# A change to a kernel

A Trainium2 kernel in Tile for eight cores. Each change is traced through the code before it is run; then its result is given, and at the end why.

## The inputs

From the reference program:

~~~python
kernel_name = 'mk_conv_preact_d1_conv_nchw96_1f175a'
_drawn_inputs = setup_float32
def setup_float32(seed: int = 0):
    np.random.seed(seed)
    _w = jnp.asarray
    def _rec_inputs():
        import jax
        import jax.numpy as jnp
        _gk = jax.random.key(0)
        x = -0.0002221 + 1 * jax.random.normal(jax.random.fold_in(_gk, 1), (4, 96, 256, 256), jnp.float32)
        return x
    x = _rec_inputs()
    def _L0_conv_setup():
        import jax, jax.numpy as jnp
        import numpy as np
        from jax import lax
        DIM = 96
        HID = int(DIM * 2.0)
        C2 = HID * 2
        P = 8
        B, H, W = (4, 256, 256)
        def _dwconv(x, w):
            return lax.conv_general_dilated(x, w, window_strides=(1, 1), padding='SAME', feature_group_count=x.shape[1], dimension_numbers=('NCHW', 'OIHW', 'NCHW'))
        key = jax.random.key(0)
        ks = jax.random.split(key, 7)
        x = jax.random.normal(ks[0], (B, DIM, H, W), dtype=jnp.float32)
        w_in = jax.random.normal(ks[1], (C2, DIM), dtype=jnp.float32) * (1.0 / np.sqrt(DIM))
        w_dw = jax.random.normal(ks[2], (C2, 1, 3, 3), dtype=jnp.float32) * (1.0 / 3.0)
        w_dw3 = jax.random.normal(ks[3], (HID, 1, 3, 3), dtype=jnp.float32) * (1.0 / 3.0)
        w_dw5 = jax.random.normal(ks[4], (HID, 1, 5, 5), dtype=jnp.float32) * (1.0 / 5.0)
        fft_filt = jnp.ones((C2, 1, 1, P, P // 2 + 1), dtype=jnp.float32)
        w_out = jax.random.normal(ks[5], (DIM, HID), dtype=jnp.float32) * (1.0 / np.sqrt(HID))
        return {'x': x, 'w_in': w_in, 'w_dw': w_dw, 'w_dw3': w_dw3, 'w_dw5': w_dw5, 'fft_filt': fft_filt, 'w_out': w_out}
    _L0_conv_all = _L0_conv_setup()
    _L0_conv_in = {k: v for k, v in _L0_conv_all.items() if k in ('w_in', 'w_dw', 'w_dw3', 'w_dw5', 'fft_filt', 'w_out', )}
    del _L0_conv_all
    return {
        "x": x,
        "L0_conv_w_in": _L0_conv_in["w_in"],
        "L0_conv_w_dw": _L0_conv_in["w_dw"],
        "L0_conv_w_dw3": _L0_conv_in["w_dw3"],
        "L0_conv_w_dw5": _L0_conv_in["w_dw5"],
        "L0_conv_fft_filt": _L0_conv_in["fft_filt"],
        "L0_conv_w_out": _L0_conv_in["w_out"],
    }
def setup_float32(seed=0):
    import zlib
    import numpy as np
    out = dict(_drawn_inputs(seed))
    spreads = {'L0_conv_fft_filt': (1.0, 0.2)}
    factors = {}
    for name, (base, spread) in spreads.items():
        noise = np.random.default_rng([zlib.crc32(name.encode()), seed]).standard_normal(out[name].shape)
        drawn = base * np.exp(spread * noise) if base else spread * noise
        out[name] = jnp.asarray(drawn.astype(out[name].dtype))
    for name, factor in factors.items():
        out[name] = (out[name] * factor).astype(out[name].dtype)
    return out
def setup_inputs():
    return {k: jnp.asarray(v).astype(jnp.bfloat16) for k, v in setup_float32(0).items()}
~~~

## The kernel

This version passes the check below. Parts that the changes do not touch are left out, as marked.

~~~python
import ml_dtypes
import numpy as np
def dft_basis():
    F=[];G=[]
    yy,xx=np.meshgrid(np.arange(8),np.arange(8),indexing='ij')
    seen=set()
    for ky in range(8):
        for kx in range(8):
            if (ky,kx) in seen: continue
            ny,nx=(-ky)%8,(-kx)%8
            seen.add((ky,kx)); seen.add((ny,nx))
            ph=2*np.pi*(ky*yy+kx*xx)/8
            if kx<=4: a=(ky,kx)
            else: a=(ny,nx)
            row=np.zeros((8,5))
            if a[1] in (0,4):
                row[a[0],a[1]]+=.5; row[(-a[0])%8,a[1]]+=.5
            else: row[a[0],a[1]]=1
            if (ky,kx)==(ny,nx):
                F.append(np.cos(ph).ravel()/8); G.append(row.ravel())
            else:
                F.append(np.cos(ph).ravel()*np.sqrt(2)/8); G.append(row.ravel())
                F.append(np.sin(ph).ravel()*np.sqrt(2)/8); G.append(row.ravel())
    return np.array(F),np.array(G)
F,SEL=dft_basis()
Fi=F.reshape(64,8,8)
def put(T,idx,h,r,c,v=1.0):
    T[idx,h*64:h*64+64]+=v*Fi[:,r,c]
def tabs():
    W0=np.zeros((128,49,128))
    for kx in range(2):
        for a in range(8):
            for b in range(8):
                col=kx*64+a*8+b
                for dr in range(-3,4):
                    for dc in range(-3,4):
                        r=4+a+dr; c=4+b+dc-8*kx
                        if 0<=r<16 and 0<=c<8: put(W0[col],(dr+3)*7+dc+3,r//8,r%8,c)
    top=np.zeros((32,105,128)); bot=np.zeros((32,105,128)); left=np.zeros((32,105,128)); right=np.zeros((32,105,128))
    for a in range(4):
        for b in range(8):
            for sr in range(-2,3):
                for ur in range(-1,2):
                    for dc in range(-3,4):
                        idx=((sr+2)*3+ur+1)*7+dc+3
                        c=4+b+dc
                        r=a+sr+ur
                        if a+sr>=0 and r>=0: put(top[a*8+b],idx,c//8,r,c%8)
                        r=4+a+sr+ur
                        if 4+a+sr<=7 and r<=7: put(bot[a*8+b],idx,c//8,r,c%8)
    for a in range(8):
        for b in range(4):
            for sc in range(-2,3):
                for uc in range(-1,2):
                    for dr in range(-3,4):
                        idx=((sc+2)*3+uc+1)*7+dr+3
                        r=4+a+dr
                        c=b+sc+uc
                        if b+sc>=0 and c>=0: put(left[a*4+b],idx,r//8,r%8,c)
                        c=4+b+sc+uc
                        if 4+b+sc<=7 and c<=7: put(right[a*4+b],idx,r//8,r%8,c)
    cor=np.zeros((4,16,225,128))
    for q in range(4):
        bt=q//2; rt=q%2
        for a in range(4):
            for b in range(4):
                ra=a+4*bt; cb=b+4*rt
                for sr in range(-2,3):
                    for sc in range(-2,3):
                        if not(0<=ra+sr<=7 and 0<=cb+sc<=7): continue
                        for ur in range(-1,2):
                            for uc in range(-1,2):
                                r=ra+sr+ur;c=cb+sc+uc
                                if 0<=r<=7 and 0<=c<=7:
                                    put(cor[q,a*4+b],((sr+2)*5+sc+2)*9+(ur+1)*3+uc+1,bt,r,c)
    return W0,top,bot,left,right,cor
def aggs():
    A49=np.zeros((225,49));AR=np.zeros((225,105));AC=np.zeros((225,105))
    E5=np.zeros((25,225));E9=np.zeros((9,225));E3=np.zeros((9,225))
    for sr in range(-2,3):
        for sc in range(-2,3):
            for ur in range(-1,2):
                for uc in range(-1,2):
                    t=((sr+2)*5+sc+2)*9+(ur+1)*3+uc+1
                    A49[t,(sr+ur+3)*7+sc+uc+3]=1
                    AR[t,((sr+2)*3+ur+1)*7+sc+uc+3]=1
                    AC[t,((sc+2)*3+uc+1)*7+sr+ur+3]=1
                    E5[(sr+2)*5+sc+2,t]=1
                    E9[(ur+1)*3+uc+1,t]=1
                    if abs(sr)<=1 and abs(sc)<=1: E3[(sr+1)*3+sc+1,t]=1
    return A49,AR,AC,E5,E9,E3
# ... lines 92 to 99 left out
BF = mybir.dt.bfloat16
F32 = mybir.dt.float32
I32 = mybir.dt.int32
ALU = mybir.AluOpType
ACTF = mybir.ActivationFunctionType
ET = mybir.EngineType
PSUM = bass.MemoryType.PSUM
AX = mybir.AxisListType
def input_shard_spec():
    return {
        "x": (("core_a", "core_b"), None, None, None),
        "L0_conv_w_dw3": ("hbm", None, None, None),
        "L0_conv_w_dw5": ("hbm", None, None, None),
    }
def _const(nc, arr, name):
    return nc.inline_tensor(np.ascontiguousarray(arr).astype(ml_dtypes.bfloat16), name=name)
def _route(arm, rank):
    base = arm.logical - arm.logical % 8
    phys = logical_to_physical_core_id(base + rank, arm.node_id_4, trn_type="TRN2")
    return PhysicalAddress.from_phys(phys, node_id=arm.node_id_4), phys
def _mask(arm, frm, to):
    base = arm.logical - arm.logical % 8
    phys = [logical_to_physical_core_id(base + r, arm.node_id_4, trn_type="TRN2") for r in (frm, to)]
    return get_dma_mask_from_physical(*phys)
def _count(arm, frm, to):
    return bin(_mask(arm, frm, to)).count("1")
def kernel(tc, ins, outs):
# ... lines 127 to 132 left out
    pid = nc.partition_id()
    hh = pid % 2
    bq = pid // 2
    kxq = pid // 4
    pq = bq % 2
    groups = [list(range(8))]
    T0, Ttop, Tbot, Tleft, Tright, Tcor = tabs()
    A49, AR, AC, E5, E9, E3 = aggs()
# ... lines 141 to 143 left out
    c_t0 = _const(nc, T0.transpose(1, 0, 2), "c_t0")
# ... lines 145 to 150 left out
    c_fbd = _const(nc, fbd, "c_fbd")
# ... lines 152 to 156 left out
    evn = [0]
    def evac(o, i):
        evn[0] += 1
        if evn[0] % 2:
            nc.scalar.copy(o, i)
        else:
            nc.vector.tensor_copy(o, i)
    with (
        tc.tile_pool(name="keep", bufs=1) as kp,
        tc.tile_pool(name="ps", bufs=1, space=PSUM) as pp,
        tc.tile_pool(name="dram", bufs=1, space=bass.MemoryType.DRAM) as dp,
    ):
        def bank(tag="m", bufs=4):
            return pp.tile([128, 512], F32, tag=tag, bufs=bufs, name=f"ps_{tag}")
        W0 = kp.tile([128, 4, 96, 64], BF, name="W0")
        wp = kp.tile([97, 3, 64], BF, name="wp")
        WO = [kp.tile([128, 3, 96], BF, name=f"WO{i}") for i in range(2)]
        FLR = kp.tile([96, 2, 256, 5], BF, name="FLR")
        landF = dp.tile([4, 96, 2048], BF, name="landF")
        setup = contextlib.ExitStack()
        up = setup.enter_context(tc.tile_pool(name="setup", bufs=1))
        Wf = up.tile([128, 4 * 192 * 48 + 16], BF, name="Wf")
        nc.gpsimd.memset(Wf[:, 4 * 192 * 48 :], 0.0)
        ident = up.tile([128, 128], BF, name="ident")
        nc.sync.dma_start(out=ident[:], in_=c_id[:, :])
        rs = up.tile([96, 1], F32, name="rs")
        xt = up.tile([97, 2, 32, 8, 8], BF, name="xt")
        xlr = up.tile([97, 2, 256, 8], BF, name="xlr")
        nc.vector.memset(xt[96:97], 1.0)
        nc.vector.memset(xlr[96:97], 1.0)
        nmean = up.tile([96, 1], F32, name="nmean")
        with tc.tile_pool(name="stat", bufs=1) as sp:
            cols = sp.tile([128, 2, 32], F32, name="cols")
            xs = [sp.tile([128, 12, 258], BF, name=f"xs{i}") for i in range(3)]
            for t in xs:
                nc.vector.memset(t[:, :, 256:258], 1.0)
            onesf = sp.tile([128, 128], F32, name="onesf")
            nc.vector.memset(onesf[:], 1.0)
            tmp = sp.tile([128, 2, 128], F32, name="tmp")
            wi = sp.tile([96, 2, 96], BF, name="wi")
            wd = sp.tile([96, 2, 9], BF, name="wd")
            ff = sp.tile([96, 2, 40], BF, name="ff")
# ... lines 199 to 206 left out
            w3 = sp.tile([96, 9], BF, name="w3")
            nc.scalar.dma_start(out=w3[:], in_=w_dw3[:, :, :, :].rearrange("c a i j -> c (a i j)"))
            w5 = sp.tile([96, 25], BF, name="w5")
            nc.scalar.dma_start(out=w5[:], in_=w_dw5[:, :, :, :].rearrange("c a i j -> c (a i j)"))
            e5 = sp.tile([25, 225], BF, name="e5")
            nc.scalar.dma_start(out=e5[:], in_=c_e5[:, :])
            e9 = sp.tile([9, 450], BF, name="e9")
            nc.scalar.dma_start(out=e9[:], in_=c_e9[:, :])
            sl = sp.tile([40, 128], BF, name="sl")
            nc.scalar.dma_start(out=sl[:], in_=c_sel[:, :])
            ag = [sp.tile([128, 259], BF, name="ag0"), sp.tile([97, 259], BF, name="ag1")]
            for t, (t0, tn) in enumerate(((0, 128), (128, 97))):
                nc.scalar.dma_start(out=ag[t][:], in_=c_ag[t0 : t0 + tn, :])
            fb = sp.tile([128, 128], BF, name="fb")
            nc.scalar.dma_start(out=fb[:], in_=c_fbd[:, :])
            for p in range(2):
                nc.scalar.dma_start(out=wi[:, p, :], in_=w_in[bass.ds(hh * 96 + 192 * p, 96), :])
            wo = sp.tile([96, 2, 96], BF, name="wo")
            nc.scalar.dma_start(out=wo[:, 0, :], in_=w_out[:, bass.ds(hh * 96, 96)])
            nc.scalar.dma_start(out=wo[:, 1, :], in_=w_out[:, bass.ds(96 - hh * 96, 96)])
            gs = sp.tile([96, 32], BF, name="gs")
# ... lines 228 to 259 left out
            st = sp.tile([128, 64], F32, name="st")
            nc.vector.tensor_copy(st[:], ps[:, 0:64])
            stp = up.tile([128, 64], F32, name="stp")
            with tc.collective(
                replica_groups=groups, shared_outs=[stp[:]], sems=1, alternate_barrier_sems=True
            ) as cc:
                for arm in tc.SwitchCoreId([ET.Pool], n=512):
# ... lines 267 to 271 left out
                    )
                    cc.wait_inc(cc.sems[0], _count(arm, rank ^ 1, rank), acquire=[stp[:]])
            nc.vector.tensor_tensor(st[:], st[:], stp[:], ALU.add)
            sel = sp.tile([96, 2, 32], F32, name="sel")
# ... lines 276 to 281 left out
            mom = sp.tile([96, 2], F32, name="mom")
# ... lines 283 to 285 left out
            msq = sp.tile([96, 1], F32, name="msq")
            nc.vector.tensor_tensor(msq[:], nmean[:], nmean[:], ALU.mult)
            var = sp.tile([96, 1], F32, name="var")
# ... lines 289 to 292 left out
            for p in range(2):
                ps = bank()
                nc.tensor.matmul(ps[0:96, 0:96], wi[:, p, :], ident[0:96, 0:96], start=True, stop=True)
                nc.vector.tensor_scalar(
# ... lines 297 to 299 left out
                    None,
                    ALU.mult,
                )
            mz = sp.tile([96, 128], BF, name="mz")
            nc.vector.memset(mz[:], 0.0)
            nc.vector.tensor_copy(mz[:, 96:97], nmean[:])
            ps = bank()
            nc.tensor.matmul(ps[:, 0:192], mz[:], wp[0:96].rearrange("q k c -> q (k c)"), start=True, stop=True)
            nc.vector.tensor_copy(wp[96:97].rearrange("q k c -> q (k c)"), ps[96:97, 0:192])
            gfl = sp.tile([128, 2, 96], F32, name="gfl")
            gfs = sp.tile([128, 96], F32, name="gfs")
            k49 = sp.tile([49, 2, 96], BF, name="k49")
            k49s = sp.tile([49, 96], BF, name="k49s")
            kRC = [sp.tile([105, 192], BF, name=f"kRC{i}") for i in range(2)]
            bpr = [sp.tile([128, 192], BF, name="bp0"), sp.tile([97, 192], BF, name="bp1")]
            wdT = sp.tile([9, 192], BF, name="wdT")
            ffT = sp.tile([40, 192], BF, name="ffT")
            w3T = sp.tile([9, 96], BF, name="w3T")
            w5T = sp.tile([25, 96], BF, name="w5T")
# ... lines 319 to 333 left out
            nc.tensor.matmul(ps[:, 0:192], sl[:], ffT[:], start=True, stop=True)
            nc.vector.tensor_copy(gfl[:].rearrange("p a c -> p (a c)"), ps[:, 0:192])
            nc.vector.tensor_copy(gfs[:].unsqueeze(1), gfl[:, bass.ds(pq, 1), :])
            for t, (t0, tn) in enumerate(((0, 128), (128, 97))):
# ... lines 338 to 342 left out
                s3 = sp.tile([128, 192], F32, name="s3")
                nc.vector.tensor_copy(s3[0:tn, :], p3[0:tn, 0:192])
                nc.vector.tensor_tensor(bpr[t][:], p5[0:tn, 0:192], s3[0:tn, :], ALU.mult)
            for dst, a0, an in ((k49[:].rearrange("t a c -> t (a c)"), 0, 49), (kRC[0][:], 49, 105), (kRC[1][:], 154, 105)):
                ps = bank()
                for t in range(2):
                    nc.tensor.matmul(ps[0:an, 0:192], ag[t][:, a0 : a0 + an], bpr[t][:], start=t == 0, stop=t == 1)
                nc.vector.tensor_copy(dst, ps[0:an, 0:192])
            nc.vector.tensor_copy(k49s[:].unsqueeze(1), k49[:, bass.ds(pq, 1), :])
            def build(n, nch, srcs, gf, dst):
                d = bank()
                for c in range(n):
                    for m, (tab, bas) in enumerate(srcs(c)):
                        nc.tensor.matmul(
                            d[:, nch * c : nch * c + nch], tab, bas, start=m == 0, stop=m == len(srcs(c)) - 1
                        )
                dg = sp.tile([128, 512], BF, name="dg", bufs=4)
                nc.vector.tensor_tensor(
                    dg[:, 0 : n * nch].rearrange("p (o c) -> p o c", o=n),
                    d[:, 0 : n * nch].rearrange("p (o c) -> p o c", o=n),
                    gf.unsqueeze(1).to_broadcast([128, n, nch]),
                    ALU.mult,
                )
                e = bank("c1", 4)
                nc.tensor.matmul(e[:, 0 : n * nch], fb[:], dg[:, 0 : n * nch], start=True, stop=True)
                nc.scalar.copy(
                    dst.rearrange("p a c o -> p a o c"),
                    e[:, 0 : n * nch].rearrange("p (o c) -> p o c", o=n).unsqueeze(1),
                )
            for c1 in range(0, 64, 20):
                nn = min(20, 64 - c1)
                t0t = sp.tile([49, 20, 128], BF, name="t0t", bufs=2)
                nc.sync.dma_start(out=t0t[:, 0:nn], in_=c_t0[:, bass.ds(64 * kxq + c1, nn), :])
                for c0 in range(0, nn, 5):
                    n = min(5, nn - c0)
                    build(
                        n,
                        96,
                        lambda c: [(t0t[:, c0 + c, :], k49s[:])],
                        gfs[:],
                        W0[:, bass.ds(bq, 1), :, c1 + c0 : c1 + c0 + n],
                    )
            def share(buf, view):
                with tc.collective(
                    replica_groups=groups, shared_outs=[buf], sems=1, alternate_barrier_sems=True
                ) as cc:
                    for arm in tc.SwitchCoreId([ET.Pool], n=512):
                        rank = arm.logical % 8
                        tot = 0
                        for d in range(1, 4):
                            peer = (rank + 2 * d) % 8
                            pa, ph = _route(arm, peer)
                            cc.remote_dma(
                                view(rank // 2),
                                view(rank // 2),
                                remote_sem=cc.sems[0],
                                pid=pa.pnc,
                                routing_id=pa.rid,
                                dma_engine_mask=_mask(arm, rank, peer),
                            )
                            tot += _count(arm, peer, rank)
                        cc.wait_inc(cc.sems[0], tot, acquire=[buf])
            share(W0[:], lambda b: W0[:, b].rearrange("p c o -> p (c o)"))
            Wf4 = Wf[:, 0 : 4 * 192 * 48].rearrange("p (a c o) -> p a c o", a=4, c=192)
            gfl2 = gfl[:].rearrange("p a c -> p (a c)")
            for sd in range(4):
                for c1 in (0, 16, 32):
                    if c1 < 32:
                        tef = sp.tile([105, 16, 128], BF, name="tef", bufs=2)
                        nc.sync.dma_start(out=tef[:], in_=c_te[sd, :, c1 : c1 + 16, :])
                    else:
                        tcf = [sp.tile([128, 16, 128], BF, name="tcf0"), sp.tile([97, 16, 128], BF, name="tcf1")]
                        for t, (t0, tn) in enumerate(((0, 128), (128, 97))):
                            nc.sync.dma_start(out=tcf[t][:], in_=c_tc[sd, t0 : t0 + tn])
                    for c0 in range(0, 16, 2):
                        build(
                            2,
                            192,
                            lambda c: [(tef[:, c0 + c, :], kRC[sd // 2][:])]
                            if c1 < 32
                            else [(tcf[t][:, c0 + c, :], bpr[t][:]) for t in range(2)],
                            gfl2,
                            Wf4[:, sd : sd + 1, :, c1 + c0 : c1 + c0 + 2],
                        )
            for e in range(2):
                xtr = sp.tile([96, 8, 256], BF, name="xtr", bufs=1)
                nc.sync.dma_start(out=xtr[:], in_=x[0, :, 248 * e : 248 * e + 8, :])
                nc.vector.tensor_copy(xlr[0:96, e, 0, 0:1], wp[0:96, 0, 0:1])
                nc.sync.dma_start(out=xlr[0:96, e], in_=x[0, :, :, 248 * e : 248 * e + 8])
                nc.vector.tensor_copy(
                    xt[0:96, e].rearrange("p j r c -> p r j c"), xtr[:].rearrange("p r (j c) -> p r j c", c=8)
                )
            for a in range(2):
                wo4 = sp.tile([96, 3, 4, 32], BF, name="wo4")
# ... lines 437 to 448 left out
        def gate(pool, p1, p2, dst, n):
            a = pool.tile([128, 512], BF, name="ga", bufs=2)
            nc.scalar.activation(a[:, 0:n], p1[:, 0:n], ACTF.Gelu)
            nc.vector.scalar_tensor_tensor(dst, p2[:, 0:n], 0.0, a[:, 0:n], ALU.max, ALU.mult)
        def gate2(pool, p1, p2, dst, n):
            a = pool.tile([128, 496], BF, name="ga", bufs=2)
            b = pool.tile([128, 496], BF, name="gb", bufs=2)
            nc.scalar.activation(a[:], p1[:, 0:n], ACTF.Gelu)
            nc.scalar.activation(b[:], p2[:, 0:n], ACTF.Relu)
            nc.vector.tensor_tensor(dst, a[:], b[:], ALU.mult)
        with tc.tile_pool(name="frame", bufs=1) as fp:
            GF = [[fp.tile([128, 31, 32], BF, name=f"GF{i}_{k}") for k in range(3)] for i in range(2)]
            for k in range(3):
                Yf = [fp.tile([128, 64, 32], BF, name=f"Yf{i}", bufs=1) for i in range(4)]
                for sd in range(4):
                    for j0 in range(0, 31, 8):
                        nj = min(8, 31 - j0)
                        ps = bank()
                        for jj in range(nj):
                            j = j0 + jj
                            if sd < 2:
                                stt = xt[:, sd, j : j + 2].rearrange("p h r c -> p (h r c)")
                            else:
                                stt = xlr[:, sd - 2, 8 * j : 8 * j + 16, :].rearrange("p r c -> p (r c)")
                            nc.tensor.matmul(ps[:, 64 * jj : 64 * jj + 64], stt, wp[:, k, :], start=True, stop=True)
                        evac(
                            Yf[sd][:, :, j0 : j0 + nj].rearrange("p c j -> p j c"),
                            ps[:, 0 : 64 * nj].rearrange("p (j c) -> p j c", c=64),
                        )
                for i in range(2):
                    PA = fp.tile([128, 32, 31], BF, name="PA", bufs=2)
                    for g in range(2):
                        b1 = [bank("c1", 4)[:, :], bank("c1", 4)[:, :]]
                        for v in range(2):
                            for c in range(16):
                                ch = 32 * g + 16 * v + c
                                for e in range(2):
                                    o0 = ((2 * i + e) * 192 + 96 * v + 32 * k + 16 * g + c) * 48
                                    nc.tensor.matmul(
                                        b1[v][64 * e : 64 * e + 64, 31 * c : 31 * c + 31],
                                        Wf[:, o0 : o0 + 64],
                                        Yf[2 * i + e][:, ch, 0:31],
                                        start=True,
                                        stop=True,
                                    )
                        gate(fp, b1[0], b1[1], PA[:, 16 * g : 16 * g + 16, :].rearrange("p c j -> p (c j)"), 496)
                    pf = PA[:].rearrange("p c j -> p (c j)")
                    nc.vector.tensor_scalar(pf, pf, 0.0, None, ALU.max)
                    nc.vector.transpose(GF[i][k][:], PA[:].rearrange("p c j -> p j c"))
            FP = fp.tile([96, 4096], BF, name="FP")
            FR = fp.tile([96, 4096], BF, name="FR")
            FPt = FP[:, 0:2048].rearrange("p (e r w) -> p e r w", e=2, r=4)
            FPl = FP[:, 2048:4096].rearrange("p (e r c) -> p e r c", e=2, c=4)
            nc.vector.memset(FPl[:, :, 0:8, :], 0.0)
# ... lines 503 to 538 left out
            with tc.collective(
                replica_groups=groups, shared_outs=[FR[:]], sems=1, alternate_barrier_sems=True
            ) as cc:
                for arm in tc.SwitchCoreId([ET.Pool], n=512):
# ... lines 543 to 545 left out
                    cc.remote_dma(
                        FR[:], FP[:], remote_sem=cc.sems[0], pid=pa.pnc, routing_id=pa.rid, dma_engine_mask=m
                    )
                    cc.wait_inc(cc.sems[0], _count(arm, rank ^ 1, rank), acquire=[FR[:]])
            FS = fp.tile([96, 2048], BF, name="FS")
# ... lines 551 to 562 left out
            nc.vector.tensor_tensor(FS[:], FS[:], FP[:, 0:2048], ALU.add)
            nc.vector.tensor_tensor(FS[:], FS[:], FR[:, 0:2048], ALU.add)
            with tc.collective(
                replica_groups=groups, shared_outs=[landF[:]], sems=1, alternate_barrier_sems=True
            ) as cc:
                for arm in tc.SwitchCoreId([ET.Pool, ET.SP], n=512):
                    rank = arm.logical % 8
                    if rank == 0:
                        cc.wait_entry_barrier(synchronizes=[])
                        cc.wait_inc(cc.sems[0], sum(_count(arm, r, 0) for r in (2, 4, 6)), acquire=[landF[:]])
                        for b in range(4):
                            for e, r0 in ((0, 252), (1, 0)):
                                src = FS[:] if b == 0 else landF[b]
                                nc.sync.dma_start(
                                    out=out[b, :, r0 : r0 + 4, :].rearrange("c r w -> c (r w)"),
                                    in_=src[:, 1024 * e : 1024 * e + 1024],
                                )
                    elif rank % 2:
                        cc.wait_entry_barrier(synchronizes=[])
                    else:
                        pa, ph = _route(arm, 0)
                        cc.remote_dma(
                            landF[rank // 2],
                            FS[:],
                            remote_sem=cc.sems[0],
                            pid=pa.pnc,
                            routing_id=pa.rid,
# ... lines 590 to 592 left out
        with tc.tile_pool(name="main", bufs=1) as mp:
            land = [dp.tile([8, 96, 4096], BF, name=f"land{g}") for g in range(8)]
            OG = [mp.tile([128, 62, 32], BF, name=f"OG{k}") for k in range(3)]
            SG = [mp.tile([128, 62, 32], BF, name=f"SG{k}") for k in range(3)]
            RG = [mp.tile([128, 62, 32], BF, name=f"RG{k}") for k in range(3)]
            ca = mp.tile([128, 64, 32], BF, name="ca")
            cb = mp.tile([128, 32, 32], BF, name="cb")
# ... lines 600 to 602 left out
            xtile = [mp.tile([97, 32, 16, 8], BF, name=f"xm{i}") for i in range(4)]
            for t in xtile:
                nc.scalar.dma_start(out=t[96:97].rearrange("p j r c -> p (j r c)"), in_=c_one[:, :])
            def store(fi, Fg):
                s, u = fi // 2, fi % 2
                for r in range(8):
                    src = Fg[:].rearrange("c r w -> c (r w)") if r == 0 else land[fi][r]
                    r0 = 16 * (4 * s + 2 * (r % 2) + u) - 4
                    a = 8 if r0 < 0 else 0
                    nc.gpsimd.dma_start(
                        out=out[r // 2, :, r0 + a : r0 + 16, :].rearrange("c r w -> c (r w)"),
                        in_=src[:, 256 * a : 4096],
                    )
            def swap():
                with tc.collective(
                    replica_groups=groups, shared_outs=[t[:] for t in RG], sems=1, alternate_barrier_sems=True
                ) as cc:
                    for arm in tc.SwitchCoreId([ET.Pool], n=512):
                        rank = arm.logical % 8
                        pa, ph = _route(arm, rank ^ 1)
                        for k in range(3):
# ... lines 624 to 630 left out
                            )
                        cc.wait_inc(cc.sems[0], 3 * _count(arm, rank ^ 1, rank), acquire=[t[:] for t in RG])
            def collect(s, Fq):
                with tc.collective(
                    replica_groups=groups,
# ... lines 636 to 638 left out
                ) as cc:
                    for arm in tc.SwitchCoreId([ET.Pool], n=512):
# ... lines 641 to 652 left out
                        else:
                            cc.wait_entry_barrier(synchronizes=[])
                            for u in range(2):
                                cc.wait_inc(
                                    cc.sems[u],
                                    sum(_count(arm, r, 0) for r in range(1, 8)),
# ... lines 659 to 662 left out
            for s in range(4):
                for i in range(4):
# ... lines 665 to 667 left out
                    for a in range(na):
                        if s == 0:
                            xg = mp.tile([96, 16, 256], BF, name="Fg", bufs=2)
                        else:
                            xg = mp.tile([96, 4, 256], BF, name="xg", bufs=2)
# ... lines 673 to 677 left out
                for k in range(3):
                    Y = mp.tile([128, 64, 4, 32], BF, name="Y", bufs=2)
# ... lines 680 to 695 left out
                    Y2 = [mp.tile([128, 32, 4, 32], BF, name=f"Y2{g}", bufs=1) for g in range(2)]
# ... lines 697 to 704 left out
                    P = mp.tile([128, 32, 124], BF, name="P", bufs=1)
# ... lines 706 to 728 left out
                for u in range(2):
                    Fg = mp.tile([96, 16, 256], BF, name="Fg", bufs=2)
# ... lines 731 to 774 left out
~~~

## The check

Each version is built for the chip and then run in the instruction-level simulator with its race detector on. The run must end, and the outputs must be finite and agree with the reference within bounds. A version can fail by a data race, a semaphore race, a deadlock, NaN or inf, wrong values, a read of memory that it has not written, or a refusal by the build. The simulator fills memory that was never written with NaN and refuses most reads of bytes that still belong to an earlier tile. Tile gives a tile its slot at its first write; tiles of one tag take their slots in the order in which the code first writes them, while other ready work may be reordered; a deadlock over slots is found when the kernel is built. The race detector takes semaphore waits and drains, with what follows from them, as order. Queue order serves between TensorE's matmuls and transposes, except in the row-tile case below; on another engine it does not order a compute instruction's write after an earlier compute instruction's read, whatever the distance. It also counts as data races, when nothing orders them, two engines on one PSUM bank and 32-partition quadrant, reads included; two matmuls from different row tiles of one tiling mode into one bank and quadrant; and two Pool instructions in which different Q7 cores both read or both write the same 16 partitions, the cores being counted from each operand's start partition. A wait on an engine's compute instruction covers its earlier compute instructions. Most reads of SBUF or PSUM bytes last written under another tensor's name are refused, padding included.

## Change 1, to the kernel above

~~~diff
--- before.py
+++ after.py
@@ -133,8 +133,6 @@
     pid = nc.partition_id()
     hh = pid % 2
     bq = pid // 2
-    kxq = pid // 4
-    pq = bq % 2
     groups = [list(range(8))]
     T0, Ttop, Tbot, Tleft, Tright, Tcor = tabs()
     A49, AR, AC, E5, E9, E3 = aggs()
@@ -175,8 +173,14 @@
         landF = dp.tile([4, 96, 2048], BF, name="landF")
         setup = contextlib.ExitStack()
         up = setup.enter_context(tc.tile_pool(name="setup", bufs=1))
-        Wf = up.tile([128, 4 * 192 * 48 + 16], BF, name="Wf")
-        nc.gpsimd.memset(Wf[:, 4 * 192 * 48 :], 0.0)
+        Wf = up.tile([128, 4 * 48 * 48 + 16], BF, name="Wf")
+        nc.gpsimd.memset(Wf[:, 4 * 48 * 48 :], 0.0)
+        wpF = up.tile([97, 4, 2, 24], BF, name="wpF")
+        Yf = up.tile([128, 4, 4, 48, 32], BF, name="Yf")
+        k49 = up.tile([49, 2, 96], BF, name="k49")
+        gfl = up.tile([128, 2, 96], F32, name="gfl")
+        fb = up.tile([128, 128], BF, name="fb")
+        nc.scalar.dma_start(out=fb[:], in_=c_fbd[:, :])
         ident = up.tile([128, 128], BF, name="ident")
         nc.sync.dma_start(out=ident[:], in_=c_id[:, :])
         rs = up.tile([96, 1], F32, name="rs")
@@ -217,8 +221,6 @@
             ag = [sp.tile([128, 259], BF, name="ag0"), sp.tile([97, 259], BF, name="ag1")]
             for t, (t0, tn) in enumerate(((0, 128), (128, 97))):
                 nc.scalar.dma_start(out=ag[t][:], in_=c_ag[t0 : t0 + tn, :])
-            fb = sp.tile([128, 128], BF, name="fb")
-            nc.scalar.dma_start(out=fb[:], in_=c_fbd[:, :])
             for p in range(2):
                 nc.scalar.dma_start(out=wi[:, p, :], in_=w_in[bass.ds(hh * 96 + 192 * p, 96), :])
             wo = sp.tile([96, 2, 96], BF, name="wo")
@@ -300,16 +302,22 @@
                     None,
                     ALU.mult,
                 )
+                nc.vector.tensor_scalar(
+                    wpF[0:96, :, p, :], ps[0:96, 0:96].rearrange("q (b c) -> q b c", b=4), rs[:], None, ALU.mult
+                )
             mz = sp.tile([96, 128], BF, name="mz")
             nc.vector.memset(mz[:], 0.0)
             nc.vector.tensor_copy(mz[:, 96:97], nmean[:])
             ps = bank()
             nc.tensor.matmul(ps[:, 0:192], mz[:], wp[0:96].rearrange("q k c -> q (k c)"), start=True, stop=True)
+            nc.tensor.matmul(
+                ps[:, 192:384], mz[:], wpF[0:96].rearrange("q b p c -> q (b p c)"), start=True, stop=True
+            )
             nc.vector.tensor_copy(wp[96:97].rearrange("q k c -> q (k c)"), ps[96:97, 0:192])
-            gfl = sp.tile([128, 2, 96], F32, name="gfl")
-            gfs = sp.tile([128, 96], F32, name="gfs")
-            k49 = sp.tile([49, 2, 96], BF, name="k49")
-            k49s = sp.tile([49, 96], BF, name="k49s")
+            nc.vector.tensor_copy(wpF[96:97].rearrange("q b p c -> q (b p c)"), ps[96:97, 192:384])
+            gfq = sp.tile([128, 2, 24], F32, name="gfq")
+            kRCq = [sp.tile([105, 2, 24], BF, name=f"kRCq{i}") for i in range(2)]
+            bpq = [sp.tile([128, 2, 24], BF, name="bpq0"), sp.tile([97, 2, 24], BF, name="bpq1")]
             kRC = [sp.tile([105, 192], BF, name=f"kRC{i}") for i in range(2)]
             bpr = [sp.tile([128, 192], BF, name="bp0"), sp.tile([97, 192], BF, name="bp1")]
             wdT = sp.tile([9, 192], BF, name="wdT")
@@ -333,7 +341,7 @@
             ps = bank()
             nc.tensor.matmul(ps[:, 0:192], sl[:], ffT[:], start=True, stop=True)
             nc.vector.tensor_copy(gfl[:].rearrange("p a c -> p (a c)"), ps[:, 0:192])
-            nc.vector.tensor_copy(gfs[:].unsqueeze(1), gfl[:, bass.ds(pq, 1), :])
+            nc.vector.tensor_copy(gfq[:], gfl[:, :, bass.ds(24 * bq, 24)])
             for t, (t0, tn) in enumerate(((0, 128), (128, 97))):
                 p3 = bank()
                 nc.tensor.matmul(p3[0:tn, 0:192], e9[:, t0 : t0 + tn], wdT[:], start=True, stop=True)
@@ -348,15 +356,18 @@
                 for t in range(2):
                     nc.tensor.matmul(ps[0:an, 0:192], ag[t][:, a0 : a0 + an], bpr[t][:], start=t == 0, stop=t == 1)
                 nc.vector.tensor_copy(dst, ps[0:an, 0:192])
-            nc.vector.tensor_copy(k49s[:].unsqueeze(1), k49[:, bass.ds(pq, 1), :])
-            def build(n, nch, srcs, gf, dst):
+            for dst, src in ((kRCq[0], kRC[0]), (kRCq[1], kRC[1]), (bpq[0], bpr[0]), (bpq[1], bpr[1])):
+                nc.vector.tensor_copy(
+                    dst[:], src[:].rearrange("t (a c) -> t a c", a=2)[:, :, bass.ds(24 * bq, 24)]
+                )
+            def build(pool, n, nch, srcs, gf, dst):
                 d = bank()
                 for c in range(n):
                     for m, (tab, bas) in enumerate(srcs(c)):
                         nc.tensor.matmul(
                             d[:, nch * c : nch * c + nch], tab, bas, start=m == 0, stop=m == len(srcs(c)) - 1
                         )
-                dg = sp.tile([128, 512], BF, name="dg", bufs=4)
+                dg = pool.tile([128, 480], BF, name="dg", bufs=4)
                 nc.vector.tensor_tensor(
                     dg[:, 0 : n * nch].rearrange("p (o c) -> p o c", o=n),
                     d[:, 0 : n * nch].rearrange("p (o c) -> p o c", o=n),
@@ -365,46 +376,37 @@
                 )
                 e = bank("c1", 4)
                 nc.tensor.matmul(e[:, 0 : n * nch], fb[:], dg[:, 0 : n * nch], start=True, stop=True)
-                nc.scalar.copy(
-                    dst.rearrange("p a c o -> p a o c"),
-                    e[:, 0 : n * nch].rearrange("p (o c) -> p o c", o=n).unsqueeze(1),
-                )
-            for c1 in range(0, 64, 20):
-                nn = min(20, 64 - c1)
-                t0t = sp.tile([49, 20, 128], BF, name="t0t", bufs=2)
-                nc.sync.dma_start(out=t0t[:, 0:nn], in_=c_t0[:, bass.ds(64 * kxq + c1, nn), :])
-                for c0 in range(0, nn, 5):
-                    n = min(5, nn - c0)
-                    build(
-                        n,
-                        96,
-                        lambda c: [(t0t[:, c0 + c, :], k49s[:])],
-                        gfs[:],
-                        W0[:, bass.ds(bq, 1), :, c1 + c0 : c1 + c0 + n],
+                nc.scalar.copy(dst.rearrange("p c o -> p o c"), e[:, 0 : n * nch].rearrange("p (o c) -> p o c", o=n))
+            for e in range(2):
+                xtr = sp.tile([96, 8, 256], BF, name="xtr", bufs=1)
+                nc.sync.dma_start(out=xtr[:], in_=x[0, :, 248 * e : 248 * e + 8, :])
+                nc.vector.tensor_copy(xlr[0:96, e, 0, 0:1], cols[0:96, 0, 20:21])
+                nc.sync.dma_start(out=xlr[0:96, e], in_=x[0, :, :, 248 * e : 248 * e + 8])
+                nc.vector.tensor_copy(
+                    xt[0:96, e].rearrange("p j r c -> p r j c"), xtr[:].rearrange("p r (j c) -> p r j c", c=8)
+                )
+            for sd in range(4):
+                for j0 in range(0, 31, 2):
+                    nj = min(2, 31 - j0)
+                    ps = bank()
+                    for jj in range(nj):
+                        j = j0 + jj
+                        if sd < 2:
+                            stt = xt[:, sd, j : j + 2].rearrange("p h r c -> p (h r c)")
+                        else:
+                            stt = xlr[:, sd - 2, 8 * j : 8 * j + 16, :].rearrange("p r c -> p (r c)")
+                        nc.tensor.matmul(
+                            ps[:, 192 * jj : 192 * jj + 192],
+                            stt,
+                            wpF[:].rearrange("q b p c -> q (b p c)"),
+                            start=True,
+                            stop=True,
+                        )
+                    evac(
+                        Yf[:, :, sd, :, j0 : j0 + nj],
+                        ps[:, 0 : 192 * nj].rearrange("p (j b c) -> p b c j", b=4, c=48),
                     )
-            def share(buf, view):
-                with tc.collective(
-                    replica_groups=groups, shared_outs=[buf], sems=1, alternate_barrier_sems=True
-                ) as cc:
-                    for arm in tc.SwitchCoreId([ET.Pool], n=512):
-                        rank = arm.logical % 8
-                        tot = 0
-                        for d in range(1, 4):
-                            peer = (rank + 2 * d) % 8
-                            pa, ph = _route(arm, peer)
-                            cc.remote_dma(
-                                view(rank // 2),
-                                view(rank // 2),
-                                remote_sem=cc.sems[0],
-                                pid=pa.pnc,
-                                routing_id=pa.rid,
-                                dma_engine_mask=_mask(arm, rank, peer),
-                            )
-                            tot += _count(arm, peer, rank)
-                        cc.wait_inc(cc.sems[0], tot, acquire=[buf])
-            share(W0[:], lambda b: W0[:, b].rearrange("p c o -> p (c o)"))
-            Wf4 = Wf[:, 0 : 4 * 192 * 48].rearrange("p (a c o) -> p a c o", a=4, c=192)
-            gfl2 = gfl[:].rearrange("p a c -> p (a c)")
+            Wf4 = Wf[:, 0 : 4 * 48 * 48].rearrange("p (a c o) -> p a c o", a=4, c=48)
             for sd in range(4):
                 for c1 in (0, 16, 32):
                     if c1 < 32:
@@ -414,24 +416,19 @@
                         tcf = [sp.tile([128, 16, 128], BF, name="tcf0"), sp.tile([97, 16, 128], BF, name="tcf1")]
                         for t, (t0, tn) in enumerate(((0, 128), (128, 97))):
                             nc.sync.dma_start(out=tcf[t][:], in_=c_tc[sd, t0 : t0 + tn])
-                    for c0 in range(0, 16, 2):
+                    for c0 in range(0, 16, 8):
                         build(
-                            2,
-                            192,
-                            lambda c: [(tef[:, c0 + c, :], kRC[sd // 2][:])]
+                            sp,
+                            8,
+                            48,
+                            lambda c: [(tef[:, c0 + c, :], kRCq[sd // 2][:].rearrange("t a c -> t (a c)"))]
                             if c1 < 32
-                            else [(tcf[t][:, c0 + c, :], bpr[t][:]) for t in range(2)],
-                            gfl2,
-                            Wf4[:, sd : sd + 1, :, c1 + c0 : c1 + c0 + 2],
+                            else [
+                                (tcf[t][:, c0 + c, :], bpq[t][:].rearrange("t a c -> t (a c)")) for t in range(2)
+                            ],
+                            gfq[:].rearrange("p a c -> p (a c)"),
+                            Wf4[:, sd, :, c1 + c0 : c1 + c0 + 8],
                         )
-            for e in range(2):
-                xtr = sp.tile([96, 8, 256], BF, name="xtr", bufs=1)
-                nc.sync.dma_start(out=xtr[:], in_=x[0, :, 248 * e : 248 * e + 8, :])
-                nc.vector.tensor_copy(xlr[0:96, e, 0, 0:1], wp[0:96, 0, 0:1])
-                nc.sync.dma_start(out=xlr[0:96, e], in_=x[0, :, :, 248 * e : 248 * e + 8])
-                nc.vector.tensor_copy(
-                    xt[0:96, e].rearrange("p j r c -> p r j c"), xtr[:].rearrange("p r (j c) -> p r j c", c=8)
-                )
             for a in range(2):
                 wo4 = sp.tile([96, 3, 4, 32], BF, name="wo4")
                 for q in range(4):
@@ -446,10 +443,6 @@
                         stop=True,
                     )
                     nc.vector.tensor_copy(WO[a][:, cb, :], ps[:, 0:96])
-        def gate(pool, p1, p2, dst, n):
-            a = pool.tile([128, 512], BF, name="ga", bufs=2)
-            nc.scalar.activation(a[:, 0:n], p1[:, 0:n], ACTF.Gelu)
-            nc.vector.scalar_tensor_tensor(dst, p2[:, 0:n], 0.0, a[:, 0:n], ALU.max, ALU.mult)
         def gate2(pool, p1, p2, dst, n):
             a = pool.tile([128, 496], BF, name="ga", bufs=2)
             b = pool.tile([128, 496], BF, name="gb", bufs=2)
@@ -457,46 +450,101 @@
             nc.scalar.activation(b[:], p2[:, 0:n], ACTF.Relu)
             nc.vector.tensor_tensor(dst, a[:], b[:], ALU.mult)
         with tc.tile_pool(name="frame", bufs=1) as fp:
-            GF = [[fp.tile([128, 31, 32], BF, name=f"GF{i}_{k}") for k in range(3)] for i in range(2)]
-            for k in range(3):
-                Yf = [fp.tile([128, 64, 32], BF, name=f"Yf{i}", bufs=1) for i in range(4)]
-                for sd in range(4):
-                    for j0 in range(0, 31, 8):
-                        nj = min(8, 31 - j0)
-                        ps = bank()
-                        for jj in range(nj):
-                            j = j0 + jj
-                            if sd < 2:
-                                stt = xt[:, sd, j : j + 2].rearrange("p h r c -> p (h r c)")
-                            else:
-                                stt = xlr[:, sd - 2, 8 * j : 8 * j + 16, :].rearrange("p r c -> p (r c)")
-                            nc.tensor.matmul(ps[:, 64 * jj : 64 * jj + 64], stt, wp[:, k, :], start=True, stop=True)
-                        evac(
-                            Yf[sd][:, :, j0 : j0 + nj].rearrange("p c j -> p j c"),
-                            ps[:, 0 : 64 * nj].rearrange("p (j c) -> p j c", c=64),
+            YR = fp.tile([128, 4, 4, 48, 32], BF, name="YR")
+            def spread(shared, dst, src):
+                with tc.collective(
+                    replica_groups=groups, shared_outs=shared, sems=1, alternate_barrier_sems=True
+                ) as cc:
+                    for arm in tc.SwitchCoreId([ET.Pool, ET.SP], n=512):
+                        rank = arm.logical % 8
+                        tot = 0
+                        for d in range(1, 4):
+                            peer = (rank + 2 * d) % 8
+                            pa, ph = _route(arm, peer)
+                            for o, i in zip(dst(rank // 2), src(peer // 2)):
+                                cc.remote_dma(
+                                    o,
+                                    i,
+                                    remote_sem=cc.sems[0],
+                                    pid=pa.pnc,
+                                    routing_id=pa.rid,
+                                    dma_engine_mask=_mask(arm, rank, peer),
+                                )
+                                tot += _count(arm, peer, rank)
+                        for o, i in zip(dst(rank // 2), src(rank // 2)):
+                            nc.sync.dma_start(out=o, in_=i)
+                        cc.wait_inc(cc.sems[0], tot, acquire=shared)
+            spread(
+                [YR[:]],
+                lambda b: [YR[:, b].rearrange("p s c j -> p (s c j)")],
+                lambda b: [Yf[:, b].rearrange("p s c j -> p (s c j)")],
+            )
+            for kx in range(2):
+                for c1 in range(0, 64, 10):
+                    nn = min(10, 64 - c1)
+                    t0t = fp.tile([49, 10, 128], BF, name="t0t", bufs=2)
+                    nc.sync.dma_start(out=t0t[:, 0:nn], in_=c_t0[:, 64 * kx + c1 : 64 * kx + c1 + nn, :])
+                    for p in range(2):
+                        for c0 in range(0, nn, 5):
+                            n = min(5, nn - c0)
+                            build(
+                                fp,
+                                n,
+                                96,
+                                lambda c: [(t0t[:, c0 + c, :], k49[:, p, :])],
+                                gfl[:, p, :],
+                                W0[:, 2 * kx + p, :, c1 + c0 : c1 + c0 + n],
+                            )
+            Z = up.tile([128, 4, 4, 48, 32], BF, name="Yf")
+            Zf = Z[:].rearrange("p a s c j -> p (a s c j)")
+            PA = [Zf[:, 2976 * i : 2976 * i + 2976].rearrange("p (b c j) -> p b c j", b=4, c=24) for i in range(2)]
+            PF = [Zf[:, 2976 * (2 + i) : 2976 * (3 + i)].rearrange("p (c j) -> p c j", c=96) for i in range(2)]
+            GF = [
+                [
+                    Zf[:, 12000 + 992 * (3 * i + k) : 12992 + 992 * (3 * i + k)].rearrange("p (j c) -> p j c", c=32)
+                    for k in range(3)
+                ]
+                for i in range(2)
+            ]
+            FS = Zf[0:96, 18000:20048]
+            for i in range(2):
+                for g in range(6):
+                    b1 = [bank("c1", 4), bank("c1", 4)]
+                    for v in range(2):
+                        for c in range(4):
+                            ch = 24 * v + 4 * g + c
+                            for e in range(2):
+                                o0 = ((2 * i + e) * 48 + ch) * 48
+                                nc.tensor.matmul(
+                                    b1[v][64 * e : 64 * e + 64, 124 * c : 124 * c + 124],
+                                    Wf[:, o0 : o0 + 64],
+                                    YR[:, :, 2 * i + e, ch, 0:31],
+                                    start=True,
+                                    stop=True,
+                                )
+                    a = fp.tile([128, 496], BF, name="ga", bufs=2)
+                    nc.scalar.activation(a[:], b1[0][:, 0:496], ACTF.Gelu)
+                    for c in range(4):
+                        nc.vector.scalar_tensor_tensor(
+                            PA[i][:, :, 4 * g + c, :],
+                            b1[1][:, 124 * c : 124 * c + 124].rearrange("p (b j) -> p b j", b=4),
+                            0.0,
+                            a[:, 124 * c : 124 * c + 124].rearrange("p (b j) -> p b j", b=4),
+                            ALU.max,
+                            ALU.mult,
                         )
-                for i in range(2):
-                    PA = fp.tile([128, 32, 31], BF, name="PA", bufs=2)
-                    for g in range(2):
-                        b1 = [bank("c1", 4)[:, :], bank("c1", 4)[:, :]]
-                        for v in range(2):
-                            for c in range(16):
-                                ch = 32 * g + 16 * v + c
-                                for e in range(2):
-                                    o0 = ((2 * i + e) * 192 + 96 * v + 32 * k + 16 * g + c) * 48
-                                    nc.tensor.matmul(
-                                        b1[v][64 * e : 64 * e + 64, 31 * c : 31 * c + 31],
-                                        Wf[:, o0 : o0 + 64],
-                                        Yf[2 * i + e][:, ch, 0:31],
-                                        start=True,
-                                        stop=True,
-                                    )
-                        gate(fp, b1[0], b1[1], PA[:, 16 * g : 16 * g + 16, :].rearrange("p c j -> p (c j)"), 496)
-                    pf = PA[:].rearrange("p c j -> p (c j)")
-                    nc.vector.tensor_scalar(pf, pf, 0.0, None, ALU.max)
-                    nc.vector.transpose(GF[i][k][:], PA[:].rearrange("p c j -> p j c"))
-            FP = fp.tile([96, 4096], BF, name="FP")
-            FR = fp.tile([96, 4096], BF, name="FR")
+                pf = Zf[:, 2976 * i : 2976 * i + 2976]
+                nc.vector.tensor_scalar(pf, pf, 0.0, None, ALU.max)
+            spread(
+                [Z[:]],
+                lambda b: [Zf[:, 2976 * (2 + i) + 744 * b : 2976 * (2 + i) + 744 * b + 744] for i in range(2)],
+                lambda b: [Zf[:, 2976 * i + 744 * b : 2976 * i + 744 * b + 744] for i in range(2)],
+            )
+            for i in range(2):
+                for k in range(3):
+                    nc.vector.transpose(GF[i][k], PF[i][:, 32 * k : 32 * k + 32, :].rearrange("p c j -> p j c"))
+            FP = up.tile([97, 2, 32, 8, 8], BF, name="xt")[0:96].rearrange("p a j r c -> p (a j r c)")
+            FR = up.tile([97, 2, 256, 8], BF, name="xlr")[0:96].rearrange("p a j c -> p (a j c)")
             FPt = FP[:, 0:2048].rearrange("p (e r w) -> p e r w", e=2, r=4)
             FPl = FP[:, 2048:4096].rearrange("p (e r c) -> p e r c", e=2, c=4)
             nc.vector.memset(FPl[:, :, 0:8, :], 0.0)
@@ -537,17 +585,16 @@
                     slot, c0 = ((1, 0), (0, 252))[e] if i == 0 else ((0, 0), (1, 252))[e]
                     evac(FPt[:, slot, :, c0 : c0 + 4], ps[0:96, 0:16].rearrange("p (r c) -> p r c", c=4))
             with tc.collective(
-                replica_groups=groups, shared_outs=[FR[:]], sems=1, alternate_barrier_sems=True
+                replica_groups=groups, shared_outs=[FR], sems=1, alternate_barrier_sems=True
             ) as cc:
                 for arm in tc.SwitchCoreId([ET.Pool], n=512):
                     rank = arm.logical % 8
                     pa, ph = _route(arm, rank ^ 1)
                     m = _mask(arm, rank, rank ^ 1)
                     cc.remote_dma(
-                        FR[:], FP[:], remote_sem=cc.sems[0], pid=pa.pnc, routing_id=pa.rid, dma_engine_mask=m
+                        FR, FP, remote_sem=cc.sems[0], pid=pa.pnc, routing_id=pa.rid, dma_engine_mask=m
                     )
-                    cc.wait_inc(cc.sems[0], _count(arm, rank ^ 1, rank), acquire=[FR[:]])
-            FS = fp.tile([96, 2048], BF, name="FS")
+                    cc.wait_inc(cc.sems[0], _count(arm, rank ^ 1, rank), acquire=[FR])
             for e, r0 in ((0, 252), (1, 0)):
                 nc.sync.dma_start(
                     out=FS[:, 1024 * e : 1024 * e + 1024], in_=x[0, :, r0 : r0 + 4, :].rearrange("c r w -> c (r w)")
@@ -560,8 +607,8 @@
                     FR[:, 2048 + 1024 * e : 3072 + 1024 * e].rearrange("p (r c) -> p r c", c=4),
                     ALU.add,
                 )
-            nc.vector.tensor_tensor(FS[:], FS[:], FP[:, 0:2048], ALU.add)
-            nc.vector.tensor_tensor(FS[:], FS[:], FR[:, 0:2048], ALU.add)
+            nc.vector.tensor_tensor(FS, FS, FP[:, 0:2048], ALU.add)
+            nc.vector.tensor_tensor(FS, FS, FR[:, 0:2048], ALU.add)
             with tc.collective(
                 replica_groups=groups, shared_outs=[landF[:]], sems=1, alternate_barrier_sems=True
             ) as cc:
@@ -572,7 +619,7 @@
                         cc.wait_inc(cc.sems[0], sum(_count(arm, r, 0) for r in (2, 4, 6)), acquire=[landF[:]])
                         for b in range(4):
                             for e, r0 in ((0, 252), (1, 0)):
-                                src = FS[:] if b == 0 else landF[b]
+                                src = FS if b == 0 else landF[b]
                                 nc.sync.dma_start(
                                     out=out[b, :, r0 : r0 + 4, :].rearrange("c r w -> c (r w)"),
                                     in_=src[:, 1024 * e : 1024 * e + 1024],
@@ -583,7 +630,7 @@
                         pa, ph = _route(arm, 0)
                         cc.remote_dma(
                             landF[rank // 2],
-                            FS[:],
+                            FS,
                             remote_sem=cc.sems[0],
                             pid=pa.pnc,
                             routing_id=pa.rid,
~~~

### Trace

**Step 1. The hunks in order.**
1. `kxq` and `pq` go; `hh` and `bq` stay.
2. `Wf` shrinks to `4 * 48 * 48 + 16`; `wpF`, `Yf [128, 4, 4, 48, 32]`, `k49`, `gfl` and `fb` are added to `up`.
3. The `fb` load moves.
4. `wpF` gets scaled weights and a bias row through `ps[:, 192:384]`.
5. `gfq`, `kRCq` and `bpq` take dynamic slices of 24 channels at `24 * bq`.
6. `build` takes a pool; `dg` becomes 480 wide.
7. The W0 build and `share` leave `stat`; the x edge loads and the Yf projection come in.
8. The Wf build uses 8 taps by 48 channels.
9. `gate` goes.
10. `YR`, `spread`, the W0 build in `frame`, `Z` on tag `Yf`, and the PA/PF/GF/FS views come in.
11. `FP` and `FR` move to tags `xt` and `xlr`; the later collectives take APs.

**Step 2. Space.** In `up`, Wf falls from 73,760 to 18,464 bytes and Yf adds 49,152, so the pool becomes smaller. In `frame`, YR is 49,152, t0t 5,120, dg 3,840 and ga 1,984, together 60,096. Printed `keep` is 55,808 and `up` about 86,300, for about 202,200 against about 212,800. That leaves over 10 KiB; tiles in the left-out frame lines are not visible. No refusal follows from the printed totals.

**Step 3. wpF.** Does every row have a writer? `wpF[0:96, :, p, :]` is written for p = 0 and 1 as 4 quarters of 24, and `wpF[96:97]` from `ps[96:97, 192:384]`. The second `start=True` in that bank clears has_written bits and not data, as the Trainium skill's page "PSUM — Partial Sum Buffer" states. Neither group accumulates further, so columns 0:192 keep their values. All 97 rows are written before the projection.

**Step 4. Quarter slices.** For bq = 0 the slice is 0:24, for bq = 3 it is 72:96, inside 96. `kRCq` has 105 rows, `bpq` 128 and 97, matching their sources. The flattened order is v * 24 + c, the same as `wpF`'s (p c) order and as `ch = 24 * v + 4 * g + c`. The largest ch is 24 + 20 + 3 = 47.

**Step 5. build.** For Wf, n = 8 and nch = 48 gives 384 columns; for W0, n = 5 and nch = 96 gives 480, equal to `dg` and below 512. The last c1 is 60, nn = 4, n = 4. The index `2 * kx + p` runs 0..3, what bq stood for before (kx = bq // 2, p = bq % 2). The 64-wide `Wf[:, o0 : o0 + 64]` at the last o0 = 191 * 48 = 9168 ends at 9232, exactly the memset pad's end. That pad is initialised.

**Step 6. The x edge.** `cols[0:96, 0, 20:21]` is read as an ordering seed. Its writer is in left-out lines, so nothing can be concluded about it. The DMA then overwrites that xlr element, and Tile tracks the write after write.

**Step 7. Projection into Yf: which columns are written?** The loop is `for j0 in range(0, 31, 2)` with `nj = min(2, 31 - j0)`. The first trip writes j = 0, 1; j0 = 14 writes 14, 15; the last, j0 = 30, has nj = 1 and writes 30. The write is `Yf[:, :, sd, :, j0 : j0 + nj]`. Over sd = 0..3 all blocks get j = 0..30. Column j = 31 of the 32 has no writer: 4 * 4 * 48 = 768 elements per partition. No memset of Yf is added, although the Wf pad has one.

**Step 8. Who reads j = 31?** The matmuls take `YR[:, :, 2 * i + e, ch, 0:31]`, so they do not. The first spread does: its source is `Yf[:, b].rearrange("p s c j -> p (s c j)")`, a contiguous 4 * 48 * 32 = 6144 elements, with j = 31 in each of the 192 rows. Three remote DMAs per core read it with b = peer // 2, and the local `nc.sync.dma_start` with b = rank // 2. Is it written earlier under another name? Yf's printed allocation follows `keep` inside `up`, with no earlier tile on its tag, so those bytes were never written and hold NaN. The check lists a read of memory not written among the failures, and these DMAs make that read on every core and schedule. That the values are never consumed does not undo the read; whether the simulator notices it in a plain copy is the remaining doubt.

**Step 9. spread counts and layout.** Each sender sends one piece per peer in the first spread and two in the second. `tot += _count(arm, peer, rank)` sits inside the piece loop, so it is the sum over the three peers, times two in the second. On receiver peer, slot rank // 2 holds the sender's batch (first) or channel quarter (second), and the source index is the receiver's quarter or batch. The local piece fills the own slot. Counts match the masks.

**Step 10. Z over Yf.** Z's first write is the `scalar_tensor_tensor` into PA, after the spread that last reads Yf, so the slot passes on without a cycle. Views: PA 0:5952, PF 5952:11904, GF 12000:17952, FS 18000:20048, within 24,576 and disjoint. PA is filled fully: 6 groups of 4 channels, 4 batches, 31 columns; each 744 slice is packed with no pad. The second spread therefore reads only written bytes, unlike the first. The local DMA writes a PF part that no peer writes, and its PA source receives no remote write.

**Step 11. Gate operands.** The bank pair is tag `c1`. ACT reads `b1[0]` and DVE reads `b1[1]`, separate banks. Two 64-partition outputs with K = 128 use different column groups, not row tiles. The DVE instruction has one PSUM input. Legal.

**Step 12. FP and FR.** Their earlier tenants' readers are the projection matmuls, before the first frame writes. FP is read on partitions 0:96 only; whether it is filled rests partly on left-out lines, unchanged in this region. FS is loaded after the acquire of Z, so it follows the peers' writes.

**Step 13. Weighing.** Arithmetic, counts, slots and PSUM use close. The remaining fault is the first spread carrying column 31 of Yf, unwritten on every schedule. It is met before any output. The expected first failure is a read of never-written memory; a NaN report is the near neighbour, and a pass is possible only if a plain DMA copy of unused padding goes unremarked.

Verdict before the run: it reads memory that it has not written, or goes out of bounds (chance of passing: 35 in 100).

### Result

The version read memory that it had not written, or went out of bounds.

~~~text
concourse.bass_interp.WorkerFailure: Worker process crashed during simulation: 1 (exit code 1), 2 (exit code 1), 3 (exit code 1), 4 (exit code 1), 5 (exit code 1), 6 (exit code 1), 7 (exit code 1), 8 (exit code 1)
Worker 1 raised RuntimeError: Attempt to read data for sbuf tensor Yf_121 (id: 13) accessed memory that's partially uninitialized
(The other workers' errors are in this exception's `raised`, and on stderr.)
~~~

## Trying a fix

Steps 7 and 8 found this. `Yf_121` is most likely the first `Yf`; "partially uninitialized" fits column 31 of its 32, 768 elements per partition, which `spread` copies. One memset supplies them and keeps each transfer one contiguous piece. `Z`, also named `Yf`, sends only packed, written slices.

~~~diff
--- before.py
+++ after.py
@@ -178,4 +178,5 @@
         wpF = up.tile([97, 4, 2, 24], BF, name="wpF")
         Yf = up.tile([128, 4, 4, 48, 32], BF, name="Yf")
+        nc.vector.memset(Yf[:].rearrange("p b s c j -> p (b s c) j")[:, :, 31:32], 0.0)
         k49 = up.tile([49, 2, 96], BF, name="k49")
         gfl = up.tile([128, 2, 96], F32, name="gfl")
~~~

The memset covers 4 * 4 * 48 = 768 elements per partition and the projection the other 31 columns, so all source rows of the first spread are written. Matmuls still read 0:31, so values do not change. No tile, bank or semaphore count is added, and Tile orders the memset before the DMAs. The remaining risk is a fault after the first spread, in the views of `Z`, the reused slots for `FP` and `FR`, or left-out lines. Chance of passing: 77 in 100.

The patched version passed the check.

The run confirms that writing column 31 before the first `spread` is enough in the simulator; the patched version was not run on a chip. The memset cures the fault: every element copied from `Yf` now has a defined value, and the redistribution stays. It costs one extra Vector instruction, and the pad still travels, 192 of 6144 elements per block.

## Why change 1 failed

The deciding rule is the check's own: most reads of memory that was never written are refused, and a copy is a read even if nothing consumes the value. Before the change each core's `Yf` tiles had only matmuls as readers, which took `0:31`; no copy touched the pad.

On a chip the code shows stale bytes going only into column 31 of `YR`, which no printed line consumes, so this fault alone would harm nothing there (not run).

The trace in hindsight. The forecast was right. Steps 7 and 8 decided it, and the result settles step 8's doubt "whether the simulator notices it in a plain copy": it does.

Recounted, these hold: 768 unwritten elements per partition, 6144 per block over 192 rows, Wf's end 9232, Z's 24,576 and PA's packed 744 slices.

Step 2's total left the left-out frame lines open, step 6 left the writer of `cols` open, and step 12 rested partly on left-out lines for `FP`. The patched version passed with all of these unchanged, so none of them fails the check there. The trace named no second fault, and none showed.

To carry over. When a tile that its writers fill only in part becomes the source of a copy, compare the elements they cover with the whole span copied, since sparing the pad in the later matmul does not spare it in the copy.
